# A change to a kernel

A Trainium2 kernel in Tile for eight cores. Each change is traced through the code before it is run; then its result is given, and at the end why.

## The inputs

From the reference program:

~~~python
kernel_name = 'mk_seq_postln_d1_jaxref_r8_f10af3'
~~~

The reference program's inputs, by name, type and shape, before any split over the cores:

~~~text
L0_attn_x: bfloat16 [4, 512, 128]
L0_attn_W_qkv: bfloat16 [384, 128]
L0_attn_W_out: bfloat16 [128, 128]
L0_ffn_gate_w: bfloat16 [64, 128]
L0_ffn_gate_bias: bfloat16 [64]
L0_ffn_Wg: bfloat16 [64, 88, 128]
L0_ffn_Wu: bfloat16 [64, 88, 128]
L0_ffn_Wd: bfloat16 [64, 128, 88]
L0_ffn_Sg: bfloat16 [176, 128]
L0_ffn_Su: bfloat16 [176, 128]
L0_ffn_Sd: bfloat16 [128, 176]
~~~

## The kernel

This version passes the check below.

~~~python
import numpy as np
import ml_dtypes
import concourse.bass as bass
from concourse import mybir
F32 = mybir.dt.float32
BF = mybir.dt.bfloat16
F16 = mybir.dt.float16
ACT = mybir.ActivationFunctionType
ALU = mybir.AluOpType
CORES = ("core_a", "core_b", "hbm")
SC = 0.0625
DEN_MIN = 1e-6 * (8.0 ** 0.5) * SC
def input_shard_spec():
    return {
        "L0_attn_x": (("core_a", "core_b"), None, None),
        "L0_ffn_Wg": (CORES, None, None),
        "L0_ffn_Wu": (CORES, None, None),
        "L0_ffn_Wd": (CORES, None, None),
        "L0_ffn_Sg": (CORES, None),
        "L0_ffn_Su": (CORES, None),
        "L0_ffn_Sd": (None, CORES),
    }
def _tables():
    p = np.arange(128)
    causal = (p[:, None] <= p[None, :]) * SC
    head = (p[:, None] // 8 == np.arange(16)[None, :]) * SC
    blk = np.repeat(head[:, :, None], 9, axis=2).reshape(128, 144)
    jm = (p[:, None] // 8 % 4 == np.arange(4)[None, :]).astype(np.float32)
    fl = np.tile(np.array([[0.0, 1.0]], np.float32), (128, 1))
    c32 = np.concatenate([jm, fl], axis=1).astype(np.float32)
    tab = np.concatenate([causal.astype(np.float16), blk.astype(np.float16),
                          np.ascontiguousarray(c32).view(np.float16)], axis=1)
    e2 = np.zeros((65, 8, 128))
    for c in range(8):
        for r in range(120):
            e2[8 * c + r % 8, c, r] = 1.0
        e2[64, c, 120:] = 1.0
    return np.ascontiguousarray(tab), e2.reshape(65, 1024).astype(ml_dtypes.bfloat16)
def kernel(tc, ins, outs):
    nc = tc.nc
    PE, DVE, ACTE, POOL, SP = nc.tensor, nc.vector, nc.scalar, nc.gpsimd, nc.sync
    ins = {k: v[tuple(slice(None) for _ in v.shape)] for k, v in ins.items()}
    out = outs[0][:, :, :]
    tab_np, e2_np = _tables()
    tab_d = nc.inline_tensor(tab_np, "ctab")
    e2_d = nc.inline_tensor(e2_np, "e2tab")
    x_d = ins["L0_attn_x"]
    from contextlib import ExitStack
    with ExitStack() as es:
        cst = es.enter_context(tc.sbuf_pool(name="cst", bufs=1))
        wk = es.enter_context(tc.sbuf_pool(name="wk", bufs=1))
        rot = es.enter_context(tc.sbuf_pool(name="rot", bufs=6))
        ps = es.enter_context(tc.psum_pool(name="ps", bufs=7))
        pacc = es.enter_context(tc.psum_pool(name="pacc", bufs=1))
        def bank(dt=F32):
            return ps.tile([128, 512 if dt == F32 else 1024], dt, name="bank", tag="bank")
        wA = wk.tile([128, 8, 768], BF, name="wA")
        wB = wk.tile([128, 8, 768], BF, name="wB")
        wD = wk.tile([128, 8, 768], BF, name="wD")
        every = wk.tile([128, 8, 256], BF, name="every")
        cc = es.enter_context(tc.collective(replica_groups=[list(range(8))],
                                            shared_outs=[wA[:], wD[:], wB[:], every[:]], sems=4))
        es.enter_context(tc.manual_schedule())
        def send(k, dst, src):
            n = cc.remote_dma_broadcast_einops(dst[:], src, remote_sem=cc.sems[k], repeat="R p f -> S p R f")
            cc.wait_inc(cc.sems[k], n, acquire=[dst[:]])
        xs = wk.tile([128, 4, 128], BF, name="xs")
        wq = wk.tile([128, 3, 128], BF, name="wq")
        natG = wk.tile([128, 768], BF, name="natG")
        natU = wk.tile([128, 768], BF, name="natU")
        natD = wk.tile([128, 768], BF, name="natD")
        tab = cst.tile([128, 284], F16, name="tab")
        wo = wk.tile([128, 128], BF, name="wo")
        gw = wk.tile([64, 128], BF, name="gw")
        gbias = cst.tile([128, 64], BF, name="gbias")
        e2 = cst.tile([65, 8, 128], BF, name="e2")
        SP.dma_start(out=xs[:], in_=x_d[0].rearrange("(p c) e -> p c e", p=128))
        ACTE.dma_start(out=wq[:], in_=ins["L0_attn_W_qkv"].rearrange("(s o) e -> o s e", o=128))
        DVE.memset(natG[96:128, :], 0.0)
        DVE.memset(natU[96:128, :], 0.0)
        DVE.memset(natD[:], 0.0)
        gu = []
        for nat, w, s in ((natG, "L0_ffn_Wg", "L0_ffn_Sg"), (natU, "L0_ffn_Wu", "L0_ffn_Su")):
            W = ins[w].rearrange("e i h -> e (i h)")
            S = ins[s].rearrange("i h -> (i h)")
            gu.append([(nat[0:112, :], W[:, 0:14 * 768].rearrange("e (i f) -> i e f", i=14)),
                       (nat[112:120, 0:512], W[:, 14 * 768:88 * 128]),
                       (nat[120:123, :], S[0:3 * 768].rearrange("(r f) -> r f", r=3)),
                       (nat[123:124, 0:512], S[3 * 768:22 * 128].rearrange("(r f) -> r f", r=1))])
        def ld(eng, w, k):
            eng.dma_start(out=gu[w][k][0], in_=gu[w][k][1])
        ld(ACTE, 1, 0)
        ACTE.preload_act_table(ACT.Exp)
        ld(SP, 0, 0)
        SP.dma_start(out=tab[:], in_=tab_d[:, :])
        ld(SP, 0, 1)
        ld(SP, 1, 1)
        for w in range(2):
            for k in (2, 3):
                ld(SP, w, k)
        SP.dma_start(out=wo[:], in_=ins["L0_attn_W_out"])
        SP.dma_start(out=gw[:], in_=ins["L0_ffn_gate_w"])
        SP.dma_start(out=gbias[:], in_=ins["L0_ffn_gate_bias"].partition_broadcast(128))
        SP.dma_start(out=e2[:], in_=e2_d[:, :].rearrange("k (c r) -> k c r", c=8))
        idb = cst.tile([128, 128], BF, name="idb")
        idh = cst.tile([128, 128], F16, name="idh")
        idf = cst.tile([128, 128], F32, name="idf")
        neg = cst.tile([128, 128], BF, name="neg")
        def ident(t):
            POOL.memset(t[:], 0.0)
            POOL.affine_select(out=t[:], in_=t[:], compare_op=ALU.not_equal, fill=1.0,
                               base=0, pattern=[[-1, 128]], channel_multiplier=1)
        ident(idb)
        nD = natD[:].rearrange("h (e i) -> h e i", e=8)
        POOL.dma_start(out=nD[:, :, 0:88], in_=ins["L0_ffn_Wd"].rearrange("e h i -> h e i"))
        POOL.dma_start(out=nD[:, 0:3, 90:96], in_=ins["L0_ffn_Sd"][:, 0:18].rearrange("h (r t) -> h r t", t=6))
        POOL.dma_start(out=nD[:, 3, 90:94], in_=ins["L0_ffn_Sd"][:, 18:22])
        POOL.memset(neg[:], 0.0)
        POOL.affine_select(out=neg[:], in_=neg[:], compare_op=ALU.is_ge, fill=-1.0e30,
                           base=0, pattern=[[1, 128]], channel_multiplier=-1)
        POOL.tensor_copy(idh[:], idb[:])
        ident(idf)
        ones = cst.tile([1, 128], BF, name="ones")
        mone = cst.tile([128, 1], F32, name="mone")
        V = wk.tile([128, 4, 16, 9], F16, name="V")
        DVE.memset(ones[:], 1.0)
        DVE.memset(mone[:], -1.0)
        DVE.memset(V[:, :, :, 8:9], 1.0)
        one512 = ones[:].unsqueeze(1).to_broadcast([1, 4, 128])
        one256 = ones[:].unsqueeze(1).to_broadcast([1, 2, 128])
        half_dv = DVE.partition_id() % 2
        wqT = wk.tile([128, 384], BF, name="wqT")
        pb = bank(BF)
        for c in range(4):
            PE.transpose(pb[:, c * 128:(c + 1) * 128], xs[:, c, :], idb[:])
        pbt = pb[:, 0:512].rearrange("p (c t) -> p t c", c=4)
        xo = wk.tile([128, 256], BF, name="xo")
        xp = wk.tile([128, 256], BF, name="xp")
        DVE.tensor_copy(xo[:].rearrange("p (t c) -> p t c", c=4), pbt[:, bass.ds(half_dv * 64, 64), :])
        DVE.tensor_copy(xp[:].rearrange("p (t c) -> p t c", c=4), pbt[:, 0:64, :])
        pb = bank(BF)
        for c in range(3):
            PE.transpose(pb[:, c * 128:(c + 1) * 128], wq[:, c, :], idb[:])
        ACTE.copy(wqT[:], pb[:, 0:384])
        own = xo[:]
        pqk = bank()
        PE.matmul(pqk[:].rearrange("p (a b) -> p a b", b=128), lhsT=ones[:], rhs=one512, start=True, stop=False,
                  skip_group_check=True)
        PE.matmul(pqk[:, 0:256], lhsT=wqT[:, 0:128], rhs=own, start=False, stop=False, skip_group_check=True)
        PE.matmul(pqk[:, 256:512], lhsT=wqT[:, 128:256], rhs=own, start=False, stop=True, skip_group_check=True)
        qkT = wk.tile([128, 512], F16, name="qkT")
        eqk = wk.tile([128, 512], F32, name="eqk")
        ACTE.activation(eqk[:], pqk[:], ACT.Exp, bias=mone[:])
        DVE.scalar_tensor_tensor(qkT[:], eqk[:], 1.0, pqk[:], op0=ALU.min, op1=ALU.max)
        jm = tab[:, 272:280].bitcast(F32)
        fl = tab[:, 280:284].bitcast(F32)
        qx = wk.tile([128, 4, 256], F16, name="qx")
        for j in range(4):
            if j < 2:
                DVE.tensor_scalar(qx[:, j, :], qkT[:, 0:256], jm[:, j:j + 1], None, op0=ALU.mult)
            else:
                ACTE.activation(qx[:, j, :], qkT[:, 0:256], ACT.Copy, scale=jm[:, j:j + 1])
        K = wk.tile([128, 4, 128], F16, name="K")
        for g in (1, 0):
            pkv = bank()
            for c in range(2):
                lt = (xp, xo)[g][:, c * 128:(c + 1) * 128]
                PE.matmul(pkv[:, c * 256:(c + 1) * 256], lhsT=lt, rhs=wqT[:, 128:384], start=(c == 0), stop=False,
                          skip_group_check=True)
                PE.matmul(pkv[:, c * 256:c * 256 + 128], lhsT=ones[:], rhs=ones[:],
                          start=False, stop=(c == 1), skip_group_check=True)
            pv = pkv[:].rearrange("p (c s d) -> p c s d", c=2, s=2)
            ek = rot.tile([128, 2, 128], F32, name="ek")
            ACTE.activation(ek[:], pv[:, :, 0, :], ACT.Exp, bias=mone[:])
            DVE.scalar_tensor_tensor(K[:, 2 * g:2 * g + 2, :], ek[:], 1.0, pv[:, :, 0, :], op0=ALU.min, op1=ALU.max)
            ACTE.copy(V[:, 2 * g:2 * g + 2, :, 0:8], pv[:, :, 1, :].rearrange("p c (h d) -> p c h d", h=16))
        mines = [wk.tile([128, 768], BF, name=f"mine{k}") for k in range(3)]
        def wtrans(w, nat):
            pb = bank(BF)
            for t in range(6):
                if w < 2:
                    src = nat[:, t * 128:(t + 1) * 128]
                else:
                    src = natP[:, t, :]
                PE.transpose(pb[:, t * 128:(t + 1) * 128], src, idb[:])
            return pb
        att = [wk.tile([128, 4, 4, 128], F16, name=f"att{c}") for c in range(2)]
        causal4 = tab[:, 0:128].unsqueeze(1).to_broadcast([128, 4, 128])
        neg4 = neg[:].unsqueeze(1).to_broadcast([128, 4, 128])
        sbanks = {}
        def premask(c, r):
            pa = bank()
            PE.matmul(pa[:].rearrange("p (j l) -> p j l", j=4), lhsT=idb[:], rhs=neg4, start=True, stop=False)
            sbanks[c, r] = pa
        def scores(c, r):
            on_act = (c, r) in sbanks
            pa = sbanks[c, r] if on_act else bank()
            pa3 = pa[:].rearrange("p (j l) -> p j l", j=4)
            PE.matmul(pa3, lhsT=qkT[32 * r:32 * r + 32, 256 + c * 128:256 + (c + 1) * 128],
                      rhs=qx[32 * r:32 * r + 32, :, c * 128:(c + 1) * 128], start=not on_act, stop=True)
            if on_act:
                ACTE.activation(att[c][:, r], pa3, ACT.Relu, scale=SC)
            else:
                DVE.tensor_tensor(att[c][:, r], pa3, causal4, op=ALU.mult)
        natP = wk.tile([128, 6, 128], BF, name="natP")
        for a in (0, 3):
            POOL.tensor_copy(natP[:, a:a + 3, :].rearrange("h t (i e) -> h t i e", e=8),
                             natD[:].rearrange("h (e i t) -> h t i e", e=8, t=6)[:, a:a + 3])
        premask(0, 1)
        premask(0, 3)
        pG = wtrans(0, natG)
        scores(0, 0)
        scores(0, 1)
        scores(0, 2)
        scores(0, 3)
        pU = wtrans(1, natU)
        ACTE.copy(mines[0][:, 0:384], pG[:, 0:384])
        DVE.tensor_copy(mines[0][:, 384:768], pU[:, 0:384])
        send(0, wA, mines[0][:])
        premask(1, 1)
        premask(1, 3)
        scores(1, 0)
        scores(1, 1)
        pD = wtrans(2, natD)
        DVE.tensor_copy(mines[1][:], pD[:, 0:768])
        send(1, wD, mines[1][:])
        scores(1, 2)
        scores(1, 3)
        ACTE.copy(mines[2][:, 0:384], pG[:, 384:768])
        ACTE.copy(mines[2][:, 384:768], pU[:, 384:768])
        send(2, wB, mines[2][:])
        flag = cst.tile([128, 1], F32, name="flag")
        DVE.tensor_copy(flag[:], fl[:, bass.ds(half_dv, 1)])
        smask = cst.tile([128, 288], F16, name="smask")
        DVE.tensor_scalar(smask[:, 0:144], tab[:, 128:272], flag[:], None, op0=ALU.mult)
        DVE.tensor_copy(smask[:, 144:288], tab[:, 128:272])
        pS = bank()
        Vf = V[:].rearrange("p c h d -> p c (h d)")
        PE.matmul(pS[:, 0:144], lhsT=K[:, 0, :], rhs=Vf[:, 0, :], start=True, stop=False, skip_group_check=True)
        PE.matmul(pS[:, 0:144], lhsT=K[:, 1, :], rhs=Vf[:, 1, :], start=False, stop=False, skip_group_check=True)
        PE.matmul(pS[:, 144:288], lhsT=K[:, 2, :], rhs=Vf[:, 2, :], start=False, stop=True, skip_group_check=True)
        S = wk.tile([128, 288], F16, name="S")
        DVE.tensor_tensor(S[:], pS[:, 0:288], smask[:], op=ALU.mult)
        pb = bank(BF)
        PE.transpose(pb[:, 0:128], wo[:], idb[:])
        PE.transpose(pb[:, 128:192], gw[:], idb[0:64, 0:64])
        woT = wk.tile([128, 128], F16, name="woT")
        gwT = wk.tile([128, 64], F32, name="gwT")
        ACTE.copy(woT[:], pb[:, 0:128])
        ACTE.copy(gwT[:], pb[:, 128:192])
        pn = bank()
        for c in range(2):
            qc = qkT[:, c * 128:(c + 1) * 128]
            po = pn[:, c * 144:(c + 1) * 144]
            PE.matmul(po, lhsT=qc, rhs=S[:, 0:144], start=(c == 0), stop=False, skip_group_check=True)
            if c == 1:
                PE.matmul(po, lhsT=qc, rhs=S[:, 144:288], start=False, stop=False, skip_group_check=True)
            for h in range(16):
                PE.matmul(po[:, h * 9:(h + 1) * 9], lhsT=att[c][:, h // 4, h % 4, :], rhs=V[:, 2 + c, h, :],
                          start=False, stop=(h == 15 and c == 1), skip_group_check=True)
        py = bank()
        for c in range(2):
            PE.matmul(py[:, c * 128:(c + 1) * 128], lhsT=xo[:, c * 128:(c + 1) * 128], rhs=idb[:],
                      start=(c == 0), stop=False, skip_group_check=True)
        ACTE.preload_act_table(ACT.Silu)
        pnv = pn[:, 0:288].rearrange("p (g d) -> p g d", d=9)
        rden = wk.tile([128, 32], F32, name="rden")
        DVE.tensor_scalar(rden[:], pnv[:, :, 8], DEN_MIN, None, op0=ALU.max)
        DVE.reciprocal(rden[:], rden[:])
        ao = wk.tile([128, 2, 128], F16, name="ao")
        DVE.tensor_tensor(ao[:].rearrange("p c (h d) -> p (c h) d", d=8), pnv[:, :, 0:8],
                          rden[:].unsqueeze(2).to_broadcast([128, 32, 8]), op=ALU.mult)
        pb = ps.tile([128, 1024], F16, name="bank16", tag="bank")
        for c in range(2):
            PE.transpose(pb[:, c * 128:(c + 1) * 128], ao[:, c, :], idh[:])
        aoT = wk.tile([128, 256], F16, name="aoT")
        DVE.tensor_copy(aoT[:], pb[:, 0:256])
        for c in range(2):
            PE.matmul(py[:, c * 128:(c + 1) * 128], lhsT=aoT[:, c * 128:(c + 1) * 128], rhs=woT[:],
                      start=False, stop=(c == 1), skip_group_check=True)
        mhalf = cst.tile([128, 2], F32, name="mhalf")
        POOL.memset(mhalf[:], -0.5)
        def layernorm(y, dst, nm):
            st = wk.tile([128, 2, 6], F32, name=nm + "st")
            mv = wk.tile([128, 2, 2], F32, name=nm + "mv")
            for c in range(2):
                DVE.bn_stats(st[:, c, :], y[c])
            for c in range(2):
                DVE.bn_aggr(mv[:, c, :], st[:, c, :])
            rs = wk.tile([128, 2], F32, name=nm + "rs")
            DVE.tensor_scalar(rs[:], mv[:, :, 1], 1e-5, None, op0=ALU.add)
            POOL.tensor_tensor(rs[:], rs[:], mhalf[:], op=ALU.pow)
            for c in range(2):
                DVE.tensor_scalar(dst[:, c, :], y[c], mv[:, c, 0:1], rs[:, c:c + 1],
                                  op0=ALU.subtract, op1=ALU.mult)
        x1 = wk.tile([128, 2, 128], F32, name="x1")
        layernorm([py[:, 0:128], py[:, 128:256]], x1, "n1")
        pf = bank()
        for c in range(2):
            PE.transpose(pf[:, c * 128:(c + 1) * 128], x1[:, c, :], idf[:])
        xb = wk.tile([128, 256], BF, name="xb")
        xf = wk.tile([128, 256], F32, name="xf")
        ACTE.copy(xb[:], pf[:, 0:256])
        DVE.tensor_copy(xf[:], pf[:, 0:256])
        pO = pacc.tile([128, 256], F32, name="pO")
        pairs = []
        for buf in (wA, wB):
            tl = [(c, t) for c in range(8) for t in range(3)]
            for k in range(0, 24, 2):
                pairs.append((buf[:].rearrange("p c (w t r) -> p c w t r", w=2, t=3), tl[k:k + 2],
                              0 if buf is wA else 3))
        n = len(pairs)
        ms = wk.tile([128, n, 512], BF, name="ms")
        rwx = wk.tile([128, 8, 256], BF, name="rwx")
        gu_banks = {}
        def gu_mm(i):
            W, tl, tb = pairs[i]
            pg, pu = bank(), bank()
            for w, pp in ((0, pg), (1, pu)):
                for k, (c, t) in enumerate(tl):
                    PE.matmul(pp[:, k * 256:(k + 1) * 256], lhsT=W[:, c, w, t, :], rhs=xb[:], start=True, stop=True)
            gu_banks[i] = (pg, pu)
        def act_part(i, evac):
            pg, pu = gu_banks[i]
            s = rot.tile([128, 512], BF, name="s")
            ACTE.activation(s[:], pg[:], ACT.Silu)
            u = pu
            if evac:
                u = rot.tile([128, 512], BF, name="u")
                ACTE.copy(u[:], pu[:])
            gu_banks[i] = (s, u)
        def mul_part(i, eng):
            s, u = gu_banks.pop(i)
            eng.tensor_tensor(ms[:, i, :], s[:], u[:], op=ALU.mult)
        hs = {}
        def hh_part(i, eng):
            W, tl, tb = pairs[i]
            c0, c1 = tl[0][0], tl[1][0]
            hh = rot.tile([128, 2, 256], BF, name="hh")
            r2 = rwx[:, c0, :].unsqueeze(1).to_broadcast([128, 2, 256]) if c0 == c1 else rwx[:, c0:c1 + 1, :]
            eng.tensor_tensor(hh[:], ms[:, i, :].rearrange("p (k t) -> p k t", k=2), r2, op=ALU.mult)
            hs[i] = hh
        def down(i):
            W, tl, tb = pairs[i]
            hh = hs.pop(i)
            for k, (c, t) in enumerate(tl):
                hv = hh[:, k, :].rearrange("p (t b) -> p b t", b=2)
                for b in range(2):
                    PE.matmul(pO[:, b * 128:(b + 1) * 128], lhsT=hv[:, b, :], rhs=wD[:, c, (tb + t) * 128:(tb + t + 1) * 128],
                              start=False, stop=(i == n - 1 and k == 1 and b == 1), skip_group_check=True)
        pl = bank()
        sc = wk.tile([128, 2, 64], F32, name="sc")
        th = wk.tile([128, 2, 64], F32, name="th")
        gb2 = cst.tile([128, 64], F32, name="gb2")
        sf = wk.tile([128, 2, 64], F32, name="sf")
        m8 = wk.tile([128, 16, 8], F32, name="m8")
        gs = wk.tile([128, 2, 8], F32, name="gs")
        g8 = wk.tile([128, 2, 8], F32, name="g8")
        gr = wk.tile([128, 2, 8], F32, name="gr")
        mk = wk.tile([128, 2, 64], F32, name="mk")
        t8 = wk.tile([128, 2, 8], F32, name="t8")
        tr = wk.tile([128, 2, 64], F32, name="tr")
        sel = wk.tile([128, 2, 64], F32, name="sel")
        ws = wk.tile([128, 2], F32, name="ws")
        rw = wk.tile([128, 2, 64], BF, name="rw")
        rwT = wk.tile([65, 256], BF, name="rwT")
        POOL.memset(rwT[64:65, :], 1.0)
        sfg = sf[:].rearrange("p c (g e) -> p (c g) e", e=8)
        def r_router():
            for c in range(2):
                PE.matmul(pl[:, c * 64:(c + 1) * 64], lhsT=xf[:, c * 128:(c + 1) * 128], rhs=gwT[:],
                          start=True, stop=True)
            for b in range(2):
                PE.matmul(pO[:, b * 128:(b + 1) * 128], lhsT=xf[:].rearrange("p (t b) -> p b t", b=2)[:, b, :],
                          rhs=idf[:], start=(b == 0), stop=False, skip_group_check=True)
            ACTE.activation(th[:], pl[:, 0:128].rearrange("p (c e) -> p c e", c=2), ACT.Tanh, scale=0.5)
        def r0():
            DVE.tensor_scalar(sc[:], th[:], 0.5, 0.5, op0=ALU.mult, op1=ALU.add)
            DVE.tensor_tensor(sf[:], sc[:], gbias[:].unsqueeze(1).to_broadcast([128, 2, 64]), op=ALU.add)
        def r1():
            for g in range(16):
                DVE.max(out=m8[:, g, :], in_=sfg[:, g, :])
        def r2():
            DVE.tensor_tensor(gs[:].rearrange("p c g -> p (c g)"), m8[:, :, 0], m8[:, :, 1], op=ALU.add)
        def r3():
            for c in range(2):
                DVE.max(out=g8[:, c, :], in_=gs[:, c, :])
        def r4():
            DVE.memset(g8[:, :, 4:8], -3.0e38)
            for c in range(2):
                DVE.match_replace(out=gr[:, c, :], in_to_replace=g8[:, c, :], in_values=gs[:, c, :],
                                  imm_value=-1.0e38)
        def r5():
            DVE.scalar_tensor_tensor(mk[:].rearrange("p c (g e) -> p (c g) e", e=8),
                                     gr[:].rearrange("p c g -> p (c g)").unsqueeze(2).to_broadcast([128, 16, 8]),
                                     -1.0e38, sfg, op0=ALU.is_equal, op1=ALU.mult)
        def r6():
            for c in range(2):
                DVE.max(out=t8[:, c, :], in_=mk[:, c, :])
        def r7():
            for c in range(2):
                DVE.match_replace(out=tr[:, c, :], in_to_replace=t8[:, c, :], in_values=mk[:, c, :],
                                  imm_value=-1.0e38)
        def r8():
            for c in range(2):
                DVE.scalar_tensor_tensor(sel[:, c, :], tr[:, c, :], -1.0e38, sc[:, c, :], op0=ALU.is_equal,
                                         op1=ALU.mult, accum_out=ws[:, c:c + 1])
        def r9():
            DVE.tensor_scalar(ws[:], ws[:], 1e-20, None, op0=ALU.add)
        def r10():
            DVE.reciprocal(ws[:], ws[:])
        def r11():
            for c in range(2):
                DVE.tensor_scalar(rw[:, c, :], sel[:, c, :], ws[:, c:c + 1], 2.5, op0=ALU.mult, op1=ALU.mult)
        def r12():
            pb = bank(BF)
            for c in range(2):
                PE.transpose(pb[0:64, c * 128:(c + 1) * 128], rw[:, c, :], idb[:])
            DVE.tensor_copy(rwT[0:64, :], pb[0:64, 0:256])
        def r13(q):
            pe = bank()
            for k in range(2):
                PE.matmul(pe[:, k * 256:(k + 1) * 256], lhsT=e2[:, 2 * q + k, :], rhs=rwT[:], start=True, stop=True)
            (ACTE.copy if q % 2 else DVE.tensor_copy)(rwx[:, 2 * q:2 * q + 2, :].rearrange("p c t -> p (c t)"), pe[:])
        EARLY = 9
        gu_mm(0)
        r_router()
        act_part(0, True)
        mul_part(0, POOL)
        steps = {1: [r0, r1], 2: [r2, r3, r4], 3: [r5, r6], 4: [r7, r8], 5: [r9, r10], 6: [r11]}
        for i in range(1, EARLY):
            gu_mm(i)
            if i == 7:
                r12()
            y = i < 6
            act_part(i, y)
            for f in steps.get(i, []):
                f()
            mul_part(i, POOL if y else DVE)
        for q in range(4):
            r13(q)
        done, sent, have = 0, 0, EARLY
        def hh_some(k):
            nonlocal done
            for _ in range(k):
                if done < have:
                    hh_part(done, POOL if done % 3 == 2 else DVE)
                    done += 1
        hh_some(1)
        for i in range(EARLY, n):
            gu_mm(i)
            while sent < done - 1:
                down(sent)
                sent += 1
            act_part(i, i % 2 == 0)
            hh_some(1)
            mul_part(i, DVE)
            have = i + 1
            hh_some(1 if i % 3 else 0)
        while done < n:
            hh_some(2)
            while sent < done - 1:
                down(sent)
                sent += 1
        while sent < n:
            down(sent)
            sent += 1
        fin = wk.tile([128, 2, 128], BF, name="fin")
        layernorm([pO[:, 0:128], pO[:, 128:256]], fin, "n2")
        send(3, every, fin[:].rearrange("p c e -> p (c e)"))
        of = out.rearrange("b t e -> (b t) e").rearrange("(r p b) e -> p r (b e)", r=8, b=2)
        SP.dma_start(out=of, in_=every[:])
~~~

## The check

Each version is built for the chip and then run in the instruction-level simulator with its race detector on. The run must end, and the outputs must be finite and agree with the reference within bounds. A version can fail by a data race, a semaphore race, a deadlock, NaN or inf, wrong values, a read of memory that it has not written, or a refusal by the build. The simulator fills memory that was never written with NaN and refuses most reads of bytes that still belong to an earlier tile. Tile gives a tile its slot at its first write; tiles of one tag take their slots in the order in which the code first writes them, while other ready work may be reordered; a deadlock over slots is found when the kernel is built.

## Change 1, to the kernel above

~~~diff
--- before.py
+++ after.py
@@ -75,7 +75,9 @@
         gbias = cst.tile([128, 64], BF, name="gbias")
         e2 = cst.tile([65, 8, 128], BF, name="e2")
         SP.dma_start(out=xs[:], in_=x_d[0].rearrange("(p c) e -> p c e", p=128))
-        ACTE.dma_start(out=wq[:], in_=ins["L0_attn_W_qkv"].rearrange("(s o) e -> o s e", o=128))
+        ACTE.dma_start(out=wq[:], in_=ins["L0_attn_W_qkv"].rearrange("(o s) e -> o s e", o=128))
+        warm = cst.tile([128, 512], BF, name="warm")
+        DVE.memset(warm[:], 0.0)
         DVE.memset(natG[96:128, :], 0.0)
         DVE.memset(natU[96:128, :], 0.0)
         DVE.memset(natD[:], 0.0)
@@ -111,13 +113,13 @@
             POOL.affine_select(out=t[:], in_=t[:], compare_op=ALU.not_equal, fill=1.0,
                                base=0, pattern=[[-1, 128]], channel_multiplier=1)
         ident(idb)
+        POOL.memset(neg[:], 0.0)
+        POOL.affine_select(out=neg[:], in_=neg[:], compare_op=ALU.is_ge, fill=-1.0e30,
+                           base=0, pattern=[[1, 128]], channel_multiplier=-1)
         nD = natD[:].rearrange("h (e i) -> h e i", e=8)
         POOL.dma_start(out=nD[:, :, 0:88], in_=ins["L0_ffn_Wd"].rearrange("e h i -> h e i"))
         POOL.dma_start(out=nD[:, 0:3, 90:96], in_=ins["L0_ffn_Sd"][:, 0:18].rearrange("h (r t) -> h r t", t=6))
         POOL.dma_start(out=nD[:, 3, 90:94], in_=ins["L0_ffn_Sd"][:, 18:22])
-        POOL.memset(neg[:], 0.0)
-        POOL.affine_select(out=neg[:], in_=neg[:], compare_op=ALU.is_ge, fill=-1.0e30,
-                           base=0, pattern=[[1, 128]], channel_multiplier=-1)
         POOL.tensor_copy(idh[:], idb[:])
         ident(idf)
         ones = cst.tile([1, 128], BF, name="ones")
@@ -126,49 +128,68 @@
         DVE.memset(ones[:], 1.0)
         DVE.memset(mone[:], -1.0)
         DVE.memset(V[:, :, :, 8:9], 1.0)
-        one512 = ones[:].unsqueeze(1).to_broadcast([1, 4, 128])
-        one256 = ones[:].unsqueeze(1).to_broadcast([1, 2, 128])
         half_dv = DVE.partition_id() % 2
+        pO = pacc.tile([128, 512], F32, name="pO")
+        def fill(k, w=512):
+            for _ in range(k):
+                PE.matmul(pO[:, 0:w], lhsT=warm[:, 0:128], rhs=warm[:, 0:w], start=True, stop=True)
+        fill(4)
+        pqk = bank()
+        PE.matmul(pqk[:].rearrange("p (a b) -> p a b", b=128), lhsT=ones[:],
+                  rhs=ones[:].unsqueeze(1).to_broadcast([1, 4, 128]), start=True, stop=False, skip_group_check=True)
+        pkvs = {}
+        for g in (1, 0):
+            pkvs[g] = bank()
+            PE.matmul(pkvs[g][:].rearrange("p (c s d) -> p c s d", c=2, s=2)[:, :, 0, :], lhsT=ones[:],
+                      rhs=ones[:].unsqueeze(1).to_broadcast([1, 2, 128]), start=True, stop=False,
+                      skip_group_check=True)
         wqT = wk.tile([128, 384], BF, name="wqT")
+        xo = wk.tile([128, 256], BF, name="xo")
+        xp = wk.tile([128, 256], BF, name="xp")
         pb = bank(BF)
         for c in range(4):
             PE.transpose(pb[:, c * 128:(c + 1) * 128], xs[:, c, :], idb[:])
         pbt = pb[:, 0:512].rearrange("p (c t) -> p t c", c=4)
-        xo = wk.tile([128, 256], BF, name="xo")
-        xp = wk.tile([128, 256], BF, name="xp")
         DVE.tensor_copy(xo[:].rearrange("p (t c) -> p t c", c=4), pbt[:, bass.ds(half_dv * 64, 64), :])
         DVE.tensor_copy(xp[:].rearrange("p (t c) -> p t c", c=4), pbt[:, 0:64, :])
         pb = bank(BF)
         for c in range(3):
             PE.transpose(pb[:, c * 128:(c + 1) * 128], wq[:, c, :], idb[:])
-        ACTE.copy(wqT[:], pb[:, 0:384])
-        own = xo[:]
-        pqk = bank()
-        PE.matmul(pqk[:].rearrange("p (a b) -> p a b", b=128), lhsT=ones[:], rhs=one512, start=True, stop=False,
-                  skip_group_check=True)
-        PE.matmul(pqk[:, 0:256], lhsT=wqT[:, 0:128], rhs=own, start=False, stop=False, skip_group_check=True)
-        PE.matmul(pqk[:, 256:512], lhsT=wqT[:, 128:256], rhs=own, start=False, stop=True, skip_group_check=True)
+        ACTE.copy(wqT[:].rearrange("p (o s) -> p o s", s=3), pb[:, 0:384].rearrange("p (s o) -> p o s", s=3))
+        neg4 = neg[:].unsqueeze(1).to_broadcast([128, 4, 128])
+        sbanks = {}
+        def premask(c, r):
+            pa = bank()
+            PE.matmul(pa[:].rearrange("p (j l) -> p j l", j=4), lhsT=idb[:], rhs=neg4, start=True, stop=False)
+            sbanks[c, r] = pa
+        premask(0, 1)
+        premask(0, 3)
+        PE.matmul(pqk[:, 0:256], lhsT=wqT[:, 0:128], rhs=xo[:], start=False, stop=False, skip_group_check=True)
+        PE.matmul(pqk[:, 256:512], lhsT=wqT[:, 128:256], rhs=xo[:], start=False, stop=True, skip_group_check=True)
         qkT = wk.tile([128, 512], F16, name="qkT")
         eqk = wk.tile([128, 512], F32, name="eqk")
-        ACTE.activation(eqk[:], pqk[:], ACT.Exp, bias=mone[:])
-        DVE.scalar_tensor_tensor(qkT[:], eqk[:], 1.0, pqk[:], op0=ALU.min, op1=ALU.max)
+        flag = cst.tile([128, 1], F32, name="flag")
+        smask = cst.tile([128, 288], F16, name="smask")
         jm = tab[:, 272:280].bitcast(F32)
         fl = tab[:, 280:284].bitcast(F32)
+        DVE.tensor_copy(flag[:], fl[:, bass.ds(half_dv, 1)])
+        DVE.tensor_scalar(smask[:, 0:144], tab[:, 128:272], flag[:], None, op0=ALU.mult)
+        DVE.tensor_copy(smask[:, 144:288], tab[:, 128:272])
         qx = wk.tile([128, 4, 256], F16, name="qx")
-        for j in range(4):
-            if j < 2:
-                DVE.tensor_scalar(qx[:, j, :], qkT[:, 0:256], jm[:, j:j + 1], None, op0=ALU.mult)
-            else:
-                ACTE.activation(qx[:, j, :], qkT[:, 0:256], ACT.Copy, scale=jm[:, j:j + 1])
         K = wk.tile([128, 4, 128], F16, name="K")
+        for h in range(2):
+            hv = slice(h * 256, h * 256 + 256)
+            ACTE.activation(eqk[:, hv], pqk[:, hv], ACT.Exp, bias=mone[:])
+            DVE.scalar_tensor_tensor(qkT[:, hv], eqk[:, hv], 1.0, pqk[:, hv], op0=ALU.min, op1=ALU.max)
+            if h == 0:
+                for j in range(4):
+                    DVE.tensor_scalar(qx[:, j, :], qkT[:, 0:256], jm[:, j:j + 1], None, op0=ALU.mult)
         for g in (1, 0):
-            pkv = bank()
+            pkv = pkvs[g]
             for c in range(2):
                 lt = (xp, xo)[g][:, c * 128:(c + 1) * 128]
-                PE.matmul(pkv[:, c * 256:(c + 1) * 256], lhsT=lt, rhs=wqT[:, 128:384], start=(c == 0), stop=False,
+                PE.matmul(pkv[:, c * 256:(c + 1) * 256], lhsT=lt, rhs=wqT[:, 128:384], start=False, stop=(c == 1),
                           skip_group_check=True)
-                PE.matmul(pkv[:, c * 256:c * 256 + 128], lhsT=ones[:], rhs=ones[:],
-                          start=False, stop=(c == 1), skip_group_check=True)
             pv = pkv[:].rearrange("p (c s d) -> p c s d", c=2, s=2)
             ek = rot.tile([128, 2, 128], F32, name="ek")
             ACTE.activation(ek[:], pv[:, :, 0, :], ACT.Exp, bias=mone[:])
@@ -186,19 +207,18 @@
             return pb
         att = [wk.tile([128, 4, 4, 128], F16, name=f"att{c}") for c in range(2)]
         causal4 = tab[:, 0:128].unsqueeze(1).to_broadcast([128, 4, 128])
-        neg4 = neg[:].unsqueeze(1).to_broadcast([128, 4, 128])
-        sbanks = {}
-        def premask(c, r):
-            pa = bank()
-            PE.matmul(pa[:].rearrange("p (j l) -> p j l", j=4), lhsT=idb[:], rhs=neg4, start=True, stop=False)
-            sbanks[c, r] = pa
-        def scores(c, r):
-            on_act = (c, r) in sbanks
-            pa = sbanks[c, r] if on_act else bank()
-            pa3 = pa[:].rearrange("p (j l) -> p j l", j=4)
-            PE.matmul(pa3, lhsT=qkT[32 * r:32 * r + 32, 256 + c * 128:256 + (c + 1) * 128],
-                      rhs=qx[32 * r:32 * r + 32, :, c * 128:(c + 1) * 128], start=not on_act, stop=True)
-            if on_act:
+        def scores(c):
+            pas = {}
+            for r in range(4):
+                on_act = (c, r) in sbanks
+                pas[r] = sbanks[c, r] if on_act else bank()
+                PE.matmul(pas[r][:].rearrange("p (j l) -> p j l", j=4),
+                          lhsT=qkT[32 * r:32 * r + 32, 256 + c * 128:256 + (c + 1) * 128],
+                          rhs=qx[32 * r:32 * r + 32, :, c * 128:(c + 1) * 128], start=not on_act, stop=True)
+            return pas
+        def mask(c, r, pas):
+            pa3 = pas[r][:].rearrange("p (j l) -> p j l", j=4)
+            if (c, r) in sbanks:
                 ACTE.activation(att[c][:, r], pa3, ACT.Relu, scale=SC)
             else:
                 DVE.tensor_tensor(att[c][:, r], pa3, causal4, op=ALU.mult)
@@ -206,34 +226,14 @@
         for a in (0, 3):
             POOL.tensor_copy(natP[:, a:a + 3, :].rearrange("h t (i e) -> h t i e", e=8),
                              natD[:].rearrange("h (e i t) -> h t i e", e=8, t=6)[:, a:a + 3])
-        premask(0, 1)
-        premask(0, 3)
+        pa0 = scores(0)
         pG = wtrans(0, natG)
-        scores(0, 0)
-        scores(0, 1)
-        scores(0, 2)
-        scores(0, 3)
         pU = wtrans(1, natU)
+        for r in range(4):
+            mask(0, r, pa0)
         ACTE.copy(mines[0][:, 0:384], pG[:, 0:384])
         DVE.tensor_copy(mines[0][:, 384:768], pU[:, 0:384])
         send(0, wA, mines[0][:])
-        premask(1, 1)
-        premask(1, 3)
-        scores(1, 0)
-        scores(1, 1)
-        pD = wtrans(2, natD)
-        DVE.tensor_copy(mines[1][:], pD[:, 0:768])
-        send(1, wD, mines[1][:])
-        scores(1, 2)
-        scores(1, 3)
-        ACTE.copy(mines[2][:, 0:384], pG[:, 384:768])
-        ACTE.copy(mines[2][:, 384:768], pU[:, 384:768])
-        send(2, wB, mines[2][:])
-        flag = cst.tile([128, 1], F32, name="flag")
-        DVE.tensor_copy(flag[:], fl[:, bass.ds(half_dv, 1)])
-        smask = cst.tile([128, 288], F16, name="smask")
-        DVE.tensor_scalar(smask[:, 0:144], tab[:, 128:272], flag[:], None, op0=ALU.mult)
-        DVE.tensor_copy(smask[:, 144:288], tab[:, 128:272])
         pS = bank()
         Vf = V[:].rearrange("p c h d -> p c (h d)")
         PE.matmul(pS[:, 0:144], lhsT=K[:, 0, :], rhs=Vf[:, 0, :], start=True, stop=False, skip_group_check=True)
@@ -241,71 +241,92 @@
         PE.matmul(pS[:, 144:288], lhsT=K[:, 2, :], rhs=Vf[:, 2, :], start=False, stop=True, skip_group_check=True)
         S = wk.tile([128, 288], F16, name="S")
         DVE.tensor_tensor(S[:], pS[:, 0:288], smask[:], op=ALU.mult)
-        pb = bank(BF)
-        PE.transpose(pb[:, 0:128], wo[:], idb[:])
-        PE.transpose(pb[:, 128:192], gw[:], idb[0:64, 0:64])
-        woT = wk.tile([128, 128], F16, name="woT")
-        gwT = wk.tile([128, 64], F32, name="gwT")
-        ACTE.copy(woT[:], pb[:, 0:128])
-        ACTE.copy(gwT[:], pb[:, 128:192])
-        pn = bank()
-        for c in range(2):
+        premask(1, 1)
+        premask(1, 3)
+        pa1 = scores(1)
+        for r in range(4):
+            mask(1, r, pa1)
+        pD = wtrans(2, natD)
+        def numer(c):
+            pn = bank()
+            po = pn[:, 0:144]
             qc = qkT[:, c * 128:(c + 1) * 128]
-            po = pn[:, c * 144:(c + 1) * 144]
-            PE.matmul(po, lhsT=qc, rhs=S[:, 0:144], start=(c == 0), stop=False, skip_group_check=True)
+            PE.matmul(po, lhsT=qc, rhs=S[:, 0:144], start=True, stop=False, skip_group_check=True)
             if c == 1:
                 PE.matmul(po, lhsT=qc, rhs=S[:, 144:288], start=False, stop=False, skip_group_check=True)
             for h in range(16):
                 PE.matmul(po[:, h * 9:(h + 1) * 9], lhsT=att[c][:, h // 4, h % 4, :], rhs=V[:, 2 + c, h, :],
-                          start=False, stop=(h == 15 and c == 1), skip_group_check=True)
-        py = bank()
-        for c in range(2):
-            PE.matmul(py[:, c * 128:(c + 1) * 128], lhsT=xo[:, c * 128:(c + 1) * 128], rhs=idb[:],
-                      start=(c == 0), stop=False, skip_group_check=True)
-        ACTE.preload_act_table(ACT.Silu)
-        pnv = pn[:, 0:288].rearrange("p (g d) -> p g d", d=9)
-        rden = wk.tile([128, 32], F32, name="rden")
-        DVE.tensor_scalar(rden[:], pnv[:, :, 8], DEN_MIN, None, op0=ALU.max)
-        DVE.reciprocal(rden[:], rden[:])
+                          start=False, stop=(h == 15), skip_group_check=True)
+            return po.rearrange("p (h d) -> p h d", d=9)
+        rden = wk.tile([128, 2, 16], F32, name="rden")
         ao = wk.tile([128, 2, 128], F16, name="ao")
-        DVE.tensor_tensor(ao[:].rearrange("p c (h d) -> p (c h) d", d=8), pnv[:, :, 0:8],
-                          rden[:].unsqueeze(2).to_broadcast([128, 32, 8]), op=ALU.mult)
-        pb = ps.tile([128, 1024], F16, name="bank16", tag="bank")
-        for c in range(2):
-            PE.transpose(pb[:, c * 128:(c + 1) * 128], ao[:, c, :], idh[:])
-        aoT = wk.tile([128, 256], F16, name="aoT")
-        DVE.tensor_copy(aoT[:], pb[:, 0:256])
-        for c in range(2):
-            PE.matmul(py[:, c * 128:(c + 1) * 128], lhsT=aoT[:, c * 128:(c + 1) * 128], rhs=woT[:],
-                      start=False, stop=(c == 1), skip_group_check=True)
+        aoT = wk.tile([128, 2, 128], F16, name="aoT")
+        woT = wk.tile([128, 128], F16, name="woT")
+        gwT = wk.tile([128, 64], F32, name="gwT")
+        x1 = wk.tile([128, 2, 128], F32, name="x1")
+        xb = wk.tile([128, 256], BF, name="xb")
+        xf = wk.tile([128, 256], F32, name="xf")
         mhalf = cst.tile([128, 2], F32, name="mhalf")
         POOL.memset(mhalf[:], -0.5)
-        def layernorm(y, dst, nm):
-            st = wk.tile([128, 2, 6], F32, name=nm + "st")
-            mv = wk.tile([128, 2, 2], F32, name=nm + "mv")
-            for c in range(2):
+        def normalise(c, pn):
+            DVE.tensor_scalar(rden[:, c], pn[:, :, 8], DEN_MIN, None, op0=ALU.max)
+            DVE.reciprocal(rden[:, c], rden[:, c])
+            DVE.tensor_tensor(ao[:, c].rearrange("p (h d) -> p h d", d=8), pn[:, :, 0:8],
+                              rden[:, c].unsqueeze(2).to_broadcast([128, 16, 8]), op=ALU.mult)
+        def out_proj(c):
+            pb = ps.tile([128, 1024], F16, name="bank16", tag="bank")
+            PE.transpose(pb[:, 0:128], ao[:, c, :], idh[:])
+            (ACTE.copy if c == 0 else DVE.tensor_copy)(aoT[:, c], pb[:, 0:128])
+            py = bank()
+            PE.matmul(py[:, 0:128], lhsT=xo[:, c * 128:(c + 1) * 128], rhs=idb[:], start=True, stop=False)
+            fill(1)
+            PE.matmul(py[:, 0:128], lhsT=aoT[:, c], rhs=woT[:], start=False, stop=True)
+            return py[:, 0:128]
+        def ln_stats(y, nm, w=1):
+            st = wk.tile([128, w, 6], F32, name=nm + "st")
+            mv = wk.tile([128, w, 2], F32, name=nm + "mv")
+            rs = wk.tile([128, w], F32, name=nm + "rs")
+            for c in range(w):
                 DVE.bn_stats(st[:, c, :], y[c])
-            for c in range(2):
+            for c in range(w):
                 DVE.bn_aggr(mv[:, c, :], st[:, c, :])
-            rs = wk.tile([128, 2], F32, name=nm + "rs")
             DVE.tensor_scalar(rs[:], mv[:, :, 1], 1e-5, None, op0=ALU.add)
-            POOL.tensor_tensor(rs[:], rs[:], mhalf[:], op=ALU.pow)
-            for c in range(2):
-                DVE.tensor_scalar(dst[:, c, :], y[c], mv[:, c, 0:1], rs[:, c:c + 1],
-                                  op0=ALU.subtract, op1=ALU.mult)
-        x1 = wk.tile([128, 2, 128], F32, name="x1")
-        layernorm([py[:, 0:128], py[:, 128:256]], x1, "n1")
-        pf = bank()
+            POOL.tensor_tensor(rs[:], rs[:], mhalf[:, 0:w], op=ALU.pow)
+            return mv, rs
+        def ln_apply(dst, y, mv, rs, c):
+            DVE.tensor_scalar(dst, y, mv[:, c, 0:1], rs[:, c:c + 1], op0=ALU.subtract, op1=ALU.mult)
+        pn0 = numer(0)
+        pb = bank(BF)
+        PE.transpose(pb[:, 0:128], wo[:], idb[:])
+        PE.transpose(pb[:, 128:192], gw[:], idb[0:64, 0:64])
+        ACTE.copy(woT[:], pb[:, 0:128])
+        ACTE.copy(mines[1][:], pD[:, 0:768])
+        send(1, wD, mines[1][:])
+        normalise(0, pn0)
+        pn1 = numer(1)
+        normalise(1, pn1)
+        py0 = out_proj(0)
+        l0 = ln_stats([py0], "n1a")
+        py1 = out_proj(1)
+        ACTE.copy(mines[2][:, 0:384], pG[:, 384:768])
+        ACTE.copy(mines[2][:, 384:768], pU[:, 384:768])
+        send(2, wB, mines[2][:])
+        ACTE.copy(gwT[:], pb[:, 128:192])
+        ACTE.preload_act_table(ACT.Silu)
+        l1 = ln_stats([py1], "n1b")
+        ln_apply(x1[:, 0, :], py0, *l0, 0)
+        ln_apply(x1[:, 1, :], py1, *l1, 0)
+        fill(5)
         for c in range(2):
-            PE.transpose(pf[:, c * 128:(c + 1) * 128], x1[:, c, :], idf[:])
-        xb = wk.tile([128, 256], BF, name="xb")
-        xf = wk.tile([128, 256], F32, name="xf")
-        ACTE.copy(xb[:], pf[:, 0:256])
-        DVE.tensor_copy(xf[:], pf[:, 0:256])
-        pO = pacc.tile([128, 256], F32, name="pO")
+            cv = slice(c * 128, (c + 1) * 128)
+            pf = bank()
+            PE.transpose(pf[:, 0:128], x1[:, c, :], idf[:])
+            ACTE.copy(xb[:, cv], pf[:, 0:128])
+            DVE.tensor_copy(xf[:, cv], pf[:, 0:128])
+            fill(2)
         pairs = []
         for buf in (wA, wB):
-            tl = [(c, t) for c in range(8) for t in range(3)]
+            tl = [(c, t) for t in range(3) for c in range(8)]
             for k in range(0, 24, 2):
                 pairs.append((buf[:].rearrange("p c (w t r) -> p c w t r", w=2, t=3), tl[k:k + 2],
                               0 if buf is wA else 3))
@@ -333,21 +354,28 @@
             s, u = gu_banks.pop(i)
             eng.tensor_tensor(ms[:, i, :], s[:], u[:], op=ALU.mult)
         hs = {}
-        def hh_part(i, eng):
-            W, tl, tb = pairs[i]
-            c0, c1 = tl[0][0], tl[1][0]
-            hh = rot.tile([128, 2, 256], BF, name="hh")
-            r2 = rwx[:, c0, :].unsqueeze(1).to_broadcast([128, 2, 256]) if c0 == c1 else rwx[:, c0:c1 + 1, :]
-            eng.tensor_tensor(hh[:], ms[:, i, :].rearrange("p (k t) -> p k t", k=2), r2, op=ALU.mult)
-            hs[i] = hh
-        def down(i):
+        def hh_quad(q, eng):
+            c0 = pairs[2 * q][1][0][0]
+            hh = rot.tile([128, 4, 256], BF, name="hh")
+            eng.tensor_tensor(hh[:], ms[:, 2 * q:2 * q + 2, :].rearrange("p i (k t) -> p (i k) t", k=2),
+                              rwx[:, c0:c0 + 4, :], op=ALU.mult)
+            hs[2 * q] = hh[:, 0:2, :]
+            hs[2 * q + 1] = hh[:, 2:4, :]
+        def hh_pair(i, eng):
+            c0 = pairs[i][1][0][0]
+            hh = rot.tile([128, 4, 256], BF, name="hh")
+            eng.tensor_tensor(hh[:, 0:2, :], ms[:, i, :].rearrange("p (k t) -> p k t", k=2), rwx[:, c0:c0 + 2, :],
+                              op=ALU.mult)
+            hs[i] = hh[:, 0:2, :]
+        def down(i, last=False):
             W, tl, tb = pairs[i]
             hh = hs.pop(i)
             for k, (c, t) in enumerate(tl):
                 hv = hh[:, k, :].rearrange("p (t b) -> p b t", b=2)
                 for b in range(2):
-                    PE.matmul(pO[:, b * 128:(b + 1) * 128], lhsT=hv[:, b, :], rhs=wD[:, c, (tb + t) * 128:(tb + t + 1) * 128],
-                              start=False, stop=(i == n - 1 and k == 1 and b == 1), skip_group_check=True)
+                    PE.matmul(pO[:, b * 128:(b + 1) * 128], lhsT=hv[:, b, :],
+                              rhs=wD[:, c, (tb + t) * 128:(tb + t + 1) * 128],
+                              start=False, stop=(last and k == 1 and b == 1), skip_group_check=True)
         pl = bank()
         sc = wk.tile([128, 2, 64], F32, name="sc")
         th = wk.tile([128, 2, 64], F32, name="th")
@@ -422,51 +450,71 @@
             for k in range(2):
                 PE.matmul(pe[:, k * 256:(k + 1) * 256], lhsT=e2[:, 2 * q + k, :], rhs=rwT[:], start=True, stop=True)
             (ACTE.copy if q % 2 else DVE.tensor_copy)(rwx[:, 2 * q:2 * q + 2, :].rearrange("p c t -> p (c t)"), pe[:])
-        EARLY = 9
         gu_mm(0)
+        gu_mm(1)
         r_router()
         act_part(0, True)
         mul_part(0, POOL)
-        steps = {1: [r0, r1], 2: [r2, r3, r4], 3: [r5, r6], 4: [r7, r8], 5: [r9, r10], 6: [r11]}
-        for i in range(1, EARLY):
-            gu_mm(i)
-            if i == 7:
-                r12()
-            y = i < 6
-            act_part(i, y)
-            for f in steps.get(i, []):
+        steps = {0: [r0], 1: [r1, r2], 2: [r3, r4], 3: [r5, r6, r7], 4: [r8, r9, r10], 5: [r11]}
+        for f in steps[0]:
+            f()
+        for i in range(1, 6):
+            gu_mm(i + 1)
+            act_part(i, True)
+            mul_part(i, POOL)
+            for f in steps[i]:
                 f()
-            mul_part(i, POOL if y else DVE)
+        gu_mm(7)
+        act_part(6, False)
+        mul_part(6, DVE)
+        r12()
+        act_part(7, False)
         for q in range(4):
             r13(q)
-        done, sent, have = 0, 0, EARLY
-        def hh_some(k):
-            nonlocal done
-            for _ in range(k):
-                if done < have:
-                    hh_part(done, POOL if done % 3 == 2 else DVE)
-                    done += 1
-        hh_some(1)
-        for i in range(EARLY, n):
-            gu_mm(i)
-            while sent < done - 1:
-                down(sent)
-                sent += 1
-            act_part(i, i % 2 == 0)
-            hh_some(1)
-            mul_part(i, DVE)
-            have = i + 1
-            hh_some(1 if i % 3 else 0)
-        while done < n:
-            hh_some(2)
-            while sent < done - 1:
-                down(sent)
-                sent += 1
-        while sent < n:
-            down(sent)
-            sent += 1
+        mul_part(7, DVE)
+        dve_q = [0, 1, 3, 4, 6, 7, 9, 10]
+        pool_q = [2, 5, 8]
+        ready = []
+        hh_quad(dve_q[0], DVE)
+        ready.append(dve_q.pop(0))
+        hh_quad(pool_q.pop(0), POOL)
+        late = [2]
+        for qd in range(4, 12):
+            for i in (2 * qd, 2 * qd + 1):
+                y = i % 2 == 0 and qd != 11
+                gu_mm(i)
+                act_part(i, y)
+            now, ready = ready, []
+            for q in now:
+                down(2 * q)
+                down(2 * q + 1)
+            mul_part(2 * qd, DVE)
+            if dve_q:
+                hh_quad(dve_q[0], DVE)
+                ready.append(dve_q.pop(0))
+            mul_part(2 * qd + 1, DVE)
+            if qd % 2 == 1:
+                ready += late
+                late = []
+                if pool_q and pool_q[0] <= qd:
+                    hh_quad(pool_q[0], POOL)
+                    late.append(pool_q.pop(0))
+        hh_pair(22, DVE)
+        for q in ready:
+            down(2 * q)
+            down(2 * q + 1)
+        hh_pair(23, DVE)
+        for q in late:
+            down(2 * q)
+            down(2 * q + 1)
+        assert not dve_q and not pool_q
+        down(22)
+        down(23, last=True)
         fin = wk.tile([128, 2, 128], BF, name="fin")
-        layernorm([pO[:, 0:128], pO[:, 128:256]], fin, "n2")
+        yo = [pO[:, 0:128], pO[:, 128:256]]
+        l2 = ln_stats(yo, "n2", 2)
+        for c in range(2):
+            ln_apply(fin[:, c, :], yo[c], *l2, c)
         send(3, every, fin[:].rearrange("p c e -> p (c e)"))
         of = out.rearrange("b t e -> (b t) e").rearrange("(r p b) e -> p r (b e)", r=8, b=2)
         SP.dma_start(out=of, in_=every[:])
~~~

### Trace

1. Hunks in diff order.
 - `wq` load regrouped `(o s)`; `warm` tile and its memset added.
 - POOL builds `neg` before the `natD` DMAs.
 - `pO` moves up and widens to [128,512] F32. `fill` writes it. `pqk` and `pkvs` open with a ones matmul.
 - `wqT` is evacuated through a permuted view. `premask(0,1)` and `premask(0,3)` move up, `flag`/`smask` move up, and `qkT` is made in halves.
 - `scores` splits into `scores` and `mask`. `pS`, `premask(1,*)` and `pD` move.
 - Numerator, normalise, projection and layernorm are split by `c` (banks `pn`, `bank16`, `py`, `pf`).
 - `tl` becomes t-major. `hh` grows to [128,4,256], with `hh_quad`/`hh_pair`. `down` gains `last`.
 - The expert loop is rewritten with `dve_q`, `pool_q`, `ready`, `late`. The tail uses `ln_stats`/`ln_apply`.

2. Weight permutation. Partition o of `wq` now holds row 3o+s at `wq[:, s, :]`. The transpose puts it in `pb` column s*128+o. The copy sends `(s o)` viewed as `p o s` into `wqT` column 3o+s, so column j holds row j. The q, k and v slices are as before.

3. Ones-first accumulation in `pkvs`. The start matmul addresses columns 0–127 and 256–383. Does the later `start=False` matmul over 256 columns add onto junk in 128–255? The Trainium skill's PSUM page says a first matmul clears the bits of the whole bank over its quadrants, and a later one overwrites where the bit is clear. So the K columns get 1 + product and the V columns get the product alone. `pqk` covers all 512 columns with ones and adds.

4. `fill` and `pO`. Every `fill` uses `start=True, stop=True` on `pO`, a full 2 KiB bank; `warm` is written by `DVE.memset(warm[:], 0.0)`. The last `fill(2)` precedes `r_router`, whose b=0 matmul has `start=True` and whose b=1 matmul finds cleared bits. The fill inside `out_proj` lands between two `py` matmuls but in `pO`'s bank, so `py` keeps its partial sum. Seven `ps` banks plus one `pacc` bank make eight.

5. Bank slots, in code order. The first seven first writes are `pqk`, two `pkvs`, two transposes and two premasks, which is exactly 7. Before `scores(0)` takes two more, the copies and the exp/elu lines have read the first five. Live tiles then are 2 premasks + 2 scores + `pG` + `pU` = 6, and the masks bring that to 2. `pS` makes 3 and is read by the `S` line. `premask(1,*)` and `scores(1)` reach 6, and the masks bring that back to 2. `pD`, `pn0` and the `wo` bank make 5. `out_proj(1)` holds `pG`, `pU`, `pb`, `py0`, `py1` = 5. `mines[2]`, `gwT` and `ln_apply` empty these. Would strict rotation collide, with `pD` (17th) on `pG` (10th)? The old order has `pD` 15th and `pG` 8th, with `pG` read later on an engine queued behind work needing `pD`; that order built, so slots come from whichever is free.

6. Attention pieces. `normalise` reads `pn[:, :, 8]` and writes `rden[:, c]` of 16 values, with one PSUM input per VectorE op. `numer(1)` adds `S[:, 144:288]` as before. The outer `pb` read by `gwT` is not rebound, because `out_proj` has its own local `pb`. `ln_stats` with w=1 uses `mhalf[:, 0:1]`, written by the POOL memset. `ln_apply(x1[:, 0, :], py0, *l0, 0)` unpacks to mv, rs, c=0.

7. Pair geometry. `tl` for t=0 gives pairs (0,1), (2,3), (4,5), (6,7), then t=1. Quad q takes pairs 2q and 2q+1, with `c0` 0 or 4, so `rwx[:, c0:c0 + 4, :]` matches. The view `p i (k t) -> p (i k) t` of `ms[:, 2q:2q+2, :]` has shape [128,4,256] at step 256. `hh` in `rot` costs 2 KiB × 6, a growth of 6 KiB, small against the partition.

8. Early expert part. `gu_mm(0)`, `gu_mm(1)` and `pl` occupy 5 banks. `act_part(0, True)` and the tanh free three. Through i=1..5 at most four are live. Products 0–5 go to POOL from SBUF copies, so POOL meets no PSUM. Products 6 and 7 are on DVE. The steps run r0 to r11 in order, then r12 and r13.

9. Who writes `ms` before each `hh_quad`? The loop body on DVE is `mul_part(2 * qd, DVE)`, then `hh_quad(dve_q[0], DVE)`, then `mul_part(2 * qd + 1, DVE)`. The queue is [0,1,3,4,6,7,9,10], and quad 0 leaves before the loop.
 - qd=4 takes quad 1 (pairs 2,3, written early).
 - qd=5 takes quad 3 (pairs 6,7, written).
 - qd=6 takes quad 4 (pairs 8,9, written at qd=4).
 - qd=7 takes quad 6 (pairs 12,13, written at qd=6).
 - qd=8 takes quad 7 (pairs 14,15, written at qd=7).
 - qd=9 takes quad 9 (pairs 18,19).

10. At qd=9 the order is `mul_part(18)`, `hh_quad(9, DVE)`, `mul_part(19)`. `hh_quad(9)` reads `ms[:, 18:20, :]`. Row 18 has been written one line above, but row 19 is written only by `mul_part(19, DVE)` one line below. Could another writer cover row 19? `ms` is a single `wk` tile of [128, 24, 512], written only by `eng.tensor_tensor(ms[:, i, :], ...)`, once per i. Could the schedule swap the two? `tc.manual_schedule()` is active, and in traced order the read precedes the write. A dependency tracker would hold the write behind the read, never the reverse. So 512 bf16 elements per partition are read with no earlier write.

11. qd=10 repeats it: quad 10 reads rows 20 and 21 after `mul_part(20)` and before `mul_part(21)`. The results feed `down(19)` and `down(21)`, so the bad values would reach `pO`, `fin` and `out`.

12. POOL quads. Quad 5 is issued at qd=5 after `mul_part(11)`. Quad 8 is issued at qd=9, since `8 <= 9`, with rows 16 and 17 written at qd=8. These follow their writers.

13. Drain of lists. At qd=11 `dve_q` is empty and `ready += late` brings in quad 8. `hh_pair(22)` and `hh_pair(23)` follow their products. The assert holds, and `down(23, last=True)` closes the group. The counts therefore conceal the ordering fault, as every pair is still consumed once.

14. Weighing. Banks, accumulation bits and the permutation close. The certain fault, on every schedule, is the DVE read of `ms[:, 19, :]` before its only write, again at row 21. The first thing expected is the read of never-written memory; NaN in the output would only be its consequence. The forecast is a failure by an unwritten read.

Verdict before the run: it reads memory that it has not written, or goes out of bounds (chance of passing: 4 in 100).

### Result

The version read memory that it had not written, or went out of bounds.

~~~text
concourse.bass_interp.WorkerFailure: Worker process crashed during simulation: 8 (exit code 1)
Worker 8 raised RuntimeError: Attempt to read data for sbuf tensor ms_414 (id: 61) accessed memory that's partially uninitialized
~~~

## Trying a fix

Step 10 found this fault and step 11 its repeat: the message's `ms_414` is the tile `ms`, read by `hh_quad(9)` before `mul_part(19)` writes row 19, then quad 10 before row 21. Worker 8 reports it. Both products must precede the quad read.

~~~diff
--- before.py
+++ after.py
@@ -490,8 +490,8 @@
                 down(2 * q + 1)
             mul_part(2 * qd, DVE)
+            mul_part(2 * qd + 1, DVE)
             if dve_q:
                 hh_quad(dve_q[0], DVE)
                 ready.append(dve_q.pop(0))
-            mul_part(2 * qd + 1, DVE)
             if qd % 2 == 1:
                 ready += late
~~~

With both products issued first, quad 9 finds rows 18 and 19 and quad 10 finds rows 20 and 21; every other quad already had its rows. The lists `ready` and `late` are unchanged, so each pair is still consumed once and the six `hh` slots turn over as before. The second product waits for no quad, and its `pu` bank frees earlier. What remains is a fault in the tail or in the values that the stopped run hid; none shows in the code. Chance of passing: 88 in 100.

The patched version passed the check.

The pass confirms that both products must precede quads 9 and 10. The patch cures the fault; it was not run on a chip. It gives up the change's quad read between the two products on every trip of `for qd in range(4, 12)` that has a DVE quad, though only qd=9 and qd=10 need that. Moving the product up on those two trips would also do. No run tested the other hunks alone.

## Why change 1 failed

The deciding rule is the check's stated refusal to read unwritten memory, applied to the order in the code. Before the change, `if done < have`, with `have = i + 1` set after `mul_part`, kept each read behind its write.

A chip would be harmed too (not run): by this order `hh` would take leftover SBUF bytes in place of the product, and `down(19)` would add them into `pO`.

The trace in hindsight. The forecast was right. Steps 10 and 11 decided it, by running `dve_q` up to the trips where it catches the producer and looking for another writer; both hold.

One count in step 5 is short: "`out_proj(1)` holds `pG`, `pU`, `pb`, `py0`, `py1` = 5" omits that call's own `bank16`. The first `py1` matmul needs only `xo` and `idb`, so it may come before the copy that reads `bank16`: up to 6, still within the 7 slots. The doubt over slots there rested on an inference from the earlier order; the failing version already built and reached the simulator, and the patched version's pass bears the slots out.

To carry over. When a loop's consumer is widened from one row to a pair of rows and fed from a hand-made queue, run the queue up to the trip where it catches the producer and check that every row of the pair is written before the read.
